# A change to a kernel

A Trainium2 kernel in raw Bass. Each change is traced through the code before it is run; then its result is given, and at the end why.

## The inputs

From the reference program:

~~~python
kernel_name = 'mk_conv_preact_d1_conv_nhwc128_6d1b78'
_drawn_inputs = setup_inputs
def setup_inputs(seed: int = 0):
    np.random.seed(seed)
    _w = jnp.asarray
    def _rec_inputs():
        import jax
        import jax.numpy as jnp
        _gk = jax.random.key(seed)
        x = -0.000125 + 0.9999 * jax.random.normal(jax.random.fold_in(_gk, 1), (16, 64, 256, 128), jnp.float32)
        return x
    x = _rec_inputs()
    def _L0_conv_setup():
        import jax, jax.numpy as jnp
        import numpy as np
        NUM_HEAD = 2
        key = jax.random.key(seed)
        k1, k2, k3 = jax.random.split(key, 3)
        B, G, L, C = (16, 64, 256, 128)
        x = jax.random.normal(k1, (B, G, L, C), dtype=jnp.float32)
        W_qkv = jax.random.normal(k2, (3 * C, C), dtype=jnp.float32) * C ** (-0.5)
        b_qkv = jax.random.normal(k3, (3 * C,), dtype=jnp.float32) * 0.02
        return {'x': x, 'W_qkv': W_qkv, 'b_qkv': b_qkv}
    _L0_conv_all = _L0_conv_setup()
    _L0_conv_in = {k: v for k, v in _L0_conv_all.items() if k in ('W_qkv', 'b_qkv', )}
    del _L0_conv_all
    return {
        "x": x,
        "L0_conv_W_qkv": _L0_conv_in["W_qkv"],
        "L0_conv_b_qkv": _L0_conv_in["b_qkv"],
    }
def setup_inputs(seed=0):
    import zlib
    import numpy as np
    out = dict(_drawn_inputs(seed))
    spreads = {}
    factors = {}
    for name, (base, spread) in spreads.items():
        noise = np.random.default_rng([zlib.crc32(name.encode()), seed]).standard_normal(out[name].shape)
        drawn = base * np.exp(spread * noise) if base else spread * noise
        out[name] = jnp.asarray(drawn.astype(out[name].dtype))
    for name, factor in factors.items():
        out[name] = (out[name] * factor).astype(out[name].dtype)
    return out
~~~

## The kernel

This version passes the check below. Lines that stand in the diff are not repeated here, as marked.

~~~python
import math
from contextlib import ExitStack
import concourse.bass as bass
from concourse import mybir
F32 = mybir.dt.float32
F32R = mybir.dt.float32r
F16 = mybir.dt.float16
I32 = mybir.dt.int32
ALU = mybir.AluOpType
ACT = mybir.ActivationFunctionType
AX = mybir.AxisListType
P = 128
UNROLL = 4
P_SCALE = 2.0 ** 15
V_TOP = 2.0 ** 14
EPS = 1e-5
def groupnorm_attention(nc: bass.Bass, x: bass.AP, w: bass.AP, b: bass.AP, out: bass.AP):
    IMAGES, ROWS, TOK, C = x.shape
    HEADS, GROUPS = 2, 32
    HC = C // HEADS
    GC = C // GROUPS
    J = TOK // P
    BLOCKS = IMAGES * ROWS
    LAST = BLOCKS - 1
    SCALE = 1.0 / math.sqrt(C)
# ... lines 26 to 42 stand in the diff
        def bank(name):
            return ctx.enter_context(nc.psum_tensor(name, [P, 512], F32))
        def sem(name):
# ... lines 46 to 78 stand in the diff
        st = sb("st", [P, 6, GROUPS])
        dev = sb("dev", [P, GROUPS, 2])
        wide = sb("wide", [P, 2, GROUPS, GC])
        norm = sb("norm", [P, 2, 2])
        mean_of = sb("mean_of", [P, P])
        var_of = sb("var_of", [P, P])
# ... lines 85 to 118 stand in the diff
        stat_mm = sem("stat_mm")
        w_loaded = sem("w_loaded")
# ... lines 121 to 150 stand in the diff
                sp.dma_start(b_in[:, t:t + 1], b[t * P:(t + 1) * P].rearrange("(d a) -> d a", a=1)).then_inc(w_loaded, 16)
# ... lines 152 to 300 stand in the diff
                if part == 0:
                    pe.wait_ge(stat_step, n + MEANS_READY)
                    pe.matmul(o_bank[:, STAT_AT:STAT_AT + GROUPS], mean_of[:, :], st[:, 0, :],
                              start=True, stop=True).then_inc(stat_mm, 1)
                elif part == 1:
                    pe.wait_ge(stat_step, n + SQUARES_READY)
                    pe.matmul(o_bank[:, STAT_AT:STAT_AT + GROUPS], var_of[:, :], st[:, 3, :], start=True, stop=True)
                    pe.transpose(o_bank[:, STAT_AT + GROUPS:STAT_AT + GROUPS + P],
                                 wide[:, 0, :, :].rearrange("p g c -> p (g c)"), ident[:, :]).then_inc(stat_mm, 1)
                else:
# ... lines 311 to 433 stand in the diff
                             ).then_inc(bn_done, 1)
            def measure_first(part, group):
                ins = dve.bn_stats(first_bn[:, group, 2 * part:2 * part + 2, :].rearrange("p a b -> p (a b)"),
                                   image[:, 0, part * LB:(part + 1) * LB, :].rearrange(
                                       "p r (j c) -> p (r j) c", j=J)[:, :, group * GC:(group + 1) * GC])
                if part == LOADS - 1:
                    ins.then_inc(bn_done, 1)
            def statistics(n, images, par, k, parts, bn, dev):
                if k > 1:
                    dve.wait_ge(stat_step, n + (k - 1))
                if k == 1:
                    dve.wait_ge(bn_done, (images + 1) * GROUPS)
                    ins = dve.tensor_reduce(st[:, 0, :], bn[:, :, :, 1], AX.X, ALU.add)
                elif k == 2:
                    dve.wait_ge(stat_mm, images * 3 + 1)
                    ins = dve.tensor_scalar(st[:, 1, :], o_bank[:, STAT_AT:STAT_AT + GROUPS], 2.0 / parts, None, ALU.mult)
                elif k == 3:
                    ins = dve.tensor_tensor(dev[:, :, :], bn[:, :, :, 1],
                                            st[:, 1, :].unsqueeze(2).broadcast_to([P, GROUPS, parts]), ALU.subtract)
                elif k == 4:
                    ins = dve.tensor_tensor(dev[:, :, :], dev[:, :, :], dev[:, :, :], ALU.mult)
                elif k == 5:
                    ins = dve.scalar_tensor_tensor(out=dev[:, :, :], in0=dev[:, :, :], scalar=HALF_COUNT * 2.0 / parts,
                                                   in1=bn[:, :, :, 2], op0=ALU.mult, op1=ALU.add)
                elif k == 6:
                    ins = dve.tensor_reduce(st[:, 3, :], dev[:, :, :], AX.X, ALU.add)
                elif k == 7:
                    ins = dve.tensor_scalar(wide[:, 0, :, :], st[:, 1, :].unsqueeze(2).broadcast_to([P, GROUPS, GC]),
                                            -1.0, None, ALU.mult)
                elif k == 8:
                    dve.wait_ge(stat_mm, images * 3 + 2)
                    ins = dve.tensor_scalar(st[:, 4, :], o_bank[:, STAT_AT:STAT_AT + GROUPS], EPS, None, ALU.add)
                elif k == 9:
                    ins = dve.tensor_copy(norm[:, par, 0:1], o_bank[:, STAT_AT + GROUPS:STAT_AT + GROUPS + 1])
                elif k == 10:
                    ins = dve.tensor_scalar(st[:, 2, :].bitcast(I32), st[:, 4, :].bitcast(I32), 1, None,
                                            ALU.logical_shift_right)
                elif k == 11:
                    ins = dve.tensor_scalar(st[:, 5, :].bitcast(I32), st[:, 2, :].bitcast(I32), -1.0,
                                            float(0x5F3759DF), ALU.mult, ALU.add)
                elif k in (12, 15, 18):
                    ins = dve.tensor_tensor(st[:, 2, :], st[:, 5, :], st[:, 5, :], ALU.mult)
                elif k in (13, 16, 19):
                    ins = dve.scalar_tensor_tensor(out=st[:, 2, :], in0=st[:, 2, :], scalar=-0.5,
                                                   in1=st[:, 4, :], op0=ALU.mult, op1=ALU.mult)
                elif k in (14, 17, 20):
                    ins = dve.scalar_tensor_tensor(out=st[:, 5, :], in0=st[:, 2, :], scalar=1.5,
                                                   in1=st[:, 5, :], op0=ALU.add, op1=ALU.mult)
                elif k == 21:
                    ins = dve.tensor_copy(wide[:, 1, :, :], st[:, 5, :].unsqueeze(2).broadcast_to([P, GROUPS, GC]))
# ... lines 484 to 497 stand in the diff
                n[0] += 1
# ... lines 499 to 527 stand in the diff
                    measure_first(part, group)
# ... lines 529 to 587 stand in the diff
            pool.wait_ge(const_done, 3)
            pool.affine_select(out=ident[:, :], in_=ident[:, :], compare_op=ALU.not_equal, fill=1.0, base=0,
                               pattern=[[-1, P]], channel_multiplier=1).then_inc(const_done, 1)
# ... lines 591 to 601 stand in the diff
    import numpy as _np
    import concourse.bacc as _bacc
    from concourse import mybir as _mybir
    from concourse.bass_utils import run_bass_kernel_spmd as _run
    nc = _bacc.Bacc("TRN2", target_bir_lowering=False, num_devices=1)
    arrays, args = {}, []
    for name in _INS:
        a = _np.ascontiguousarray(inputs[name])
        arrays[f"in_{name}_dram"] = a
        args.append(nc.dram_tensor(f"in_{name}_dram", a.shape, _mybir.dt.from_np(a.dtype), kind="ExternalInput").ap())
    shape = inputs["x"].shape
    args.append(nc.dram_tensor("out_0_dram", shape, _mybir.dt.float32, kind="ExternalOutput").ap())
    groupnorm_attention(nc, *args)
    r = _run(nc, [arrays], core_ids=[0])
    return r.results[0]["out_0_dram"]
~~~

## The check

Each version is built for the chip and then run in the instruction-level simulator with its race detector on. The run must end, and the outputs must be finite and agree with the reference within bounds. A version can fail by a data race, a semaphore race, a deadlock, NaN or inf, wrong values, a read of memory that it has not written, or a refusal by the build. The simulator fills memory that was never written with NaN and refuses most reads of bytes that still belong to an earlier tile.

## Change 1, to the kernel above

~~~diff
--- before.py
+++ after.py
@@ -26,17 +26,18 @@
     NORM_COUNT = ROWS * TOK * GC
     HALF_COUNT = ROWS * J * GC // 2
     assert C == P and J == 2 and ROWS * J * GC == 512 and BLOCKS % UNROLL == 0
-    PAIRS = ROWS // 2
     FINISH = 12
     STATS_FROM = ROWS - FINISH - GROUPS
     assert STATS_FROM % UNROLL == 0 and FINISH % UNROLL == 0
     X_AHEAD = 2
-    MEASURE = "measure"
+    MEASURE, LOAD = "measure", "load"
     LOADS = 4
-    assert LOADS * UNROLL <= STATS_FROM
     LB = ROWS // LOADS
+    SETTLE = UNROLL
+    assert SETTLE + LOADS * UNROLL <= STATS_FROM
+    QK, PAIR = HEADS * J * TOK, HEADS * J * J
     x_img = x.rearrange("n r (p j) c -> n p r (j c)", j=J)
-    out_pairs = out.rearrange("n (k r) (p j) c -> (n k) p r (j c)", r=2, j=J)
+    out_rows = out.rearrange("n r (p j) c -> (n r) p (j c)", j=J)
     with ExitStack() as ctx:
         def sb(name, shape, dt=F32):
             return ctx.enter_context(nc.sbuf_tensor(name, shape, dt))
@@ -46,33 +47,31 @@
             return ctx.enter_context(nc.semaphore(name))
         image = sb("image", [P, 2, ROWS, J * C])
         x_ring = sb("x_ring", [P, 4, J * C])
-        xb_ring = sb("xb_ring", [P, 4, J * C])
         y_ring = sb("y_ring", [P, 4, J * C])
-        xc_hi = sb("xc_hi", [P, 2, TOK], F32R)
-        xc_lo = sb("xc_lo", [P, 2, TOK], F32R)
-        qk_hi = sb("qk_hi", [P, 2, 2, TOK], F32R)
-        qk_lo = sb("qk_lo", [P, 2, 2, TOK], F32R)
-        prob = sb("prob", [P, 2, HEADS, J, TOK])
-        p_hi = sb("p_hi", [P, 2, HEADS, J * TOK], F16)
-        p_lo = sb("p_lo", [P, 2, HEADS, J * TOK], F16)
-        v_full = sb("v_full", [P, 2, J, HEADS, HC])
+        xc = sb("xc", [P, 4, TOK])
+        qk = sb("qk", [P, 2, 2, TOK])
+        prob = sb("prob", [P, 2, QK])
+        p_hi = sb("p_hi", [P, 2, QK], F16)
+        p_lo = sb("p_lo", [P, 2, QK], F16)
+        pt_hi = sb("pt_hi", [P, 4, PAIR, P], F16)
+        pt_lo = sb("pt_lo", [P, 4, PAIR, P], F16)
         v_hi = sb("v_hi", [P, 4, J, HEADS, HC + 1], F16)
         v_lo = sb("v_lo", [P, 4, J, HEADS, HC + 1], F16)
         neg_max = sb("neg_max", [P, 2, HEADS, J])
         rsum = sb("rsum", [P, 2, J * HEADS])
         o_norm = sb("o_norm", [P, 2, J * HEADS, HC])
-        o_back = sb("o_back", [P, 2, J * HEADS * HC])
         ident = sb("ident", [P, P])
         w_in = sb("w_in", [P, 3, C])
         b_in = sb("b_in", [P, 3])
         w_t = sb("w_t", [P, 3, C])
-        w_norm = sb("w_norm", [P, 3, C])
-        w_hi = sb("w_hi", [P, 2, 3, C], F32R)
-        w_lo = sb("w_lo", [P, 2, 3, C], F32R)
-        v_bound = sb("v_bound", [P, 4])
+        w_norm = sb("w_norm", [P, 2, 3, C])
+        bound = sb("bound", [P, 3])
+        v_scale = sb("v_scale", [P, 4])
         spread = sb("spread", [P, 2, P])
-        v_back = sb("v_back", [P, J, C])
-        v_bias = sb("v_bias", [P, J, C])
+        vb_row = sb("vb_row", [P, C])
+        vb_hi = sb("vb_hi", [P, C], F16)
+        vb_split = sb("vb_split", [P, C], F16)
+        half_ones = sb("half_ones", [P, P], F16)
         bn = sb("bn", [P, GROUPS, 2, 3])
         first_bn = sb("first_bn", [P, GROUPS, 2 * LOADS, 3])
         first_dev = sb("first_dev", [P, GROUPS, 2 * LOADS])
@@ -85,34 +84,30 @@
         xt_bank = bank("xt_bank")
         qk_bank = bank("qk_bank")
         v_bank = bank("v_bank")
-        s_bank = [bank(f"s_bank{h}") for h in range(HEADS)]
-        t_bank = [bank(f"t_bank{h}") for h in range(HEADS)]
+        s_bank = [[bank(f"s_bank{m}{h}") for h in range(HEADS)] for m in range(2)]
         o_bank = bank("o_bank")
         o_view = o_bank[:, 0:J * HEADS * (HC + 1)].rearrange("p (a c) -> p a c", c=HC + 1)
         first_in = [sem(f"first_in{i}") for i in range(LOADS)]
         loaded = [sem(f"loaded{i}") for i in range(2)]
         ring_in = [sem(f"ring_in{i}") for i in range(2)]
         stored = [sem(f"stored{i}") for i in range(2)]
+        hi_in = [sem(f"hi_in{i}") for i in range(2)]
+        lo_in = [sem(f"lo_in{i}") for i in range(2)]
         xt_done = sem("xt_done")
-        xhi_done = sem("xhi_done")
-        xlo_done = sem("xlo_done")
-        xb_done = sem("xb_done")
+        xc_done = sem("xc_done")
         qk_done = sem("qk_done")
-        qkhi_done = sem("qkhi_done")
-        qklo_done = sem("qklo_done")
+        qkc_done = sem("qkc_done")
         v_done = sem("v_done")
         vhi_done = sem("vhi_done")
         vlo_done = sem("vlo_done")
         s_done = sem("s_done")
         max_done = [sem(f"max_done{h}") for h in range(HEADS)]
-        exp_done = [sem(f"exp_done{h}") for h in range(HEADS)]
-        t_done = [sem(f"t_done{h}") for h in range(HEADS)]
-        phi_done = [sem(f"phi_done{h}") for h in range(HEADS)]
-        plo_done = [sem(f"plo_done{h}") for h in range(HEADS)]
+        exp_done = sem("exp_done")
+        phi_done = sem("phi_done")
+        plo_done = sem("plo_done")
         pv_done = sem("pv_done")
         rsum_done = sem("rsum_done")
         o_done = sem("o_done")
-        back_done = sem("back_done")
         y_done = sem("y_done")
         bn_done = sem("bn_done")
         stat_step = sem("stat_step")
@@ -121,30 +116,95 @@
         const_done = sem("const_done")
         setup_dve = sem("setup_dve")
         setup_pe = sem("setup_pe")
-        STAT_STEPS = 25
+        STAT_STEPS = 23
         MEANS_READY, SQUARES_READY, RSTD_READY = 1, 7, 21
         STAT_AT = J * HEADS * (HC + 1)
         STAT_MM_AT = (0, 2, 6)
         STAT_OPS_AT = {0: ((1,),), 1: ((2,), (3,), (4,), (5,)), 2: ((6,), (7,)), 3: ((8, 9), (10,), (11,), (12,)),
                        4: ((13,), (14,), (15,), (16,)), 5: ((17,), (18,), (19,), (20,)), 6: ((21,),),
-                       7: ((22,), (23,), (24,), (25,))}
+                       7: ((22,), (23,))}
         block = ctx.enter_context(nc.Block())
         def known_below(base, n):
             return isinstance(base, int) and base < n
+        def landed(base, v):
+            return base * 8 + 16 * (v // 2 + 1)
+        def apart(eng):
+            eng.wait_ge(w_loaded, 64)
+        def schedule(eng, order, share=None):
+            def step(base, first_row, u, par, row=None, what=None):
+                def run(lead, stage, *head):
+                    v = u + lead
+                    if isinstance(base, int) and not 0 <= base + v <= LAST:
+                        return
+                    if row is None:
+                        at = (par, first_row + v)
+                    else:
+                        at = (par if 0 <= row + lead < ROWS else 1 - par, (row + lead) % ROWS)
+                    stage(*head, base, v, at)
+                def next_image(place):
+                    if what is not None and (place == MEASURE) == (what[0] == MEASURE):
+                        share(base, u, par, what, place)
+                order(run, next_image)
+            def run_image(img, par, first, last):
+                g = img * ROWS
+                start = SETTLE
+                if first:
+                    start = 2 * UNROLL
+                    for i in range(-2 * UNROLL, start):
+                        step(i // UNROLL * UNROLL, i // UNROLL * UNROLL, i % UNROLL, par, None,
+                             (LOAD, img + 1, 0) if i == UNROLL else None)
+                else:
+                    for i in range(SETTLE):
+                        step(g + i // UNROLL * UNROLL, 0, i % UNROLL, par, i)
+                with eng.Fori(0, (STATS_FROM - start) // UNROLL) as t:
+                    for u in range(UNROLL):
+                        step(t * UNROLL + g + start, t * UNROLL + start, u, par, None,
+                             (LOAD, img + 1, t + (start - SETTLE) // UNROLL) if u == 0 and not last else None)
+                with eng.Fori(0, GROUPS // UNROLL) as t:
+                    for u in range(UNROLL):
+                        step(t * UNROLL + g + STATS_FROM, t * UNROLL + STATS_FROM, u, par, None,
+                             None if last else (MEASURE, img + 1, t * UNROLL + u))
+                for i in range(FINISH):
+                    row = ROWS - FINISH + i
+                    step(g + row // UNROLL * UNROLL, 0, row % UNROLL, par, row,
+                         None if last else ("finish", img + 1, i))
+                if last:
+                    for i in range(2 * UNROLL):
+                        step(g + ROWS + i // UNROLL * UNROLL, 0, i % UNROLL, par, ROWS + i)
+            run_image(0, 0, True, False)
+            with eng.Fori(0, IMAGES // 2 - 1) as q:
+                for s in range(2):
+                    run_image(q * 2 + (1 + s), 1 - s, False, False)
+            run_image(IMAGES - 1, (IMAGES - 1) % 2, False, True)
         @block.sync
         def _(sp):
-            def load_image(img, part, parity):
-                rows = bass.ds(part * LB, LB)
-                sp.dma_start(image[:, parity, rows, :], x_img[img, :, rows, :]).then_inc(loaded[parity], 16)
-            def refill(g0, row0, parity, k):
-                if not known_below(g0, UNROLL):
-                    sp.wait_ge(xt_done, g0 + (2 * k + 2 - 4))
-                    sp.wait_ge(xb_done, g0 + (2 * k + 2 - 4))
-                sp.dma_start(x_ring[:, 2 * k:2 * k + 2, :],
-                             image[:, parity, bass.ds(row0 + 2 * k, 2), :]).then_inc(ring_in[k], 16)
-            def store(g0, pair0, k):
-                sp.wait_ge(y_done, g0 + (2 * k + 2))
-                sp.dma_start(out_pairs[bass.ds(pair0 + k, 1)].rearrange("a p r c -> (a p) r c"),
+            def refill(base, v, at):
+                par, row = at
+                if v % 2:
+                    return
+                k = v % 4 // 2
+                if known_below(base, 2 - v):
+                    sp.wait_ge(first_in[0], 16)
+                if not known_below(base, 4 - v):
+                    sp.wait_ge(xt_done, base + (v - 2))
+                sp.dma_start(x_ring[:, 2 * k:2 * k + 2, :], image[:, par, bass.ds(row, 2), :]).then_inc(ring_in[k], 16)
+            def transpose_high(base, v, at):
+                if not known_below(base, 4 - v):
+                    sp.wait_ge(pv_done, base + (v - 3))
+                    apart(sp)
+                sp.wait_ge(phi_done, base + (v + 1))
+                apart(sp)
+                sp.dma_start_transpose(pt_hi[:, v % 4, :, :], p_hi[:, v % 2, :]).then_inc(hi_in[v % 2], 16)
+            def transpose_low(base, v, at):
+                sp.wait_ge(plo_done, base + (v + 1))
+                apart(sp)
+                sp.dma_start_transpose(pt_lo[:, v % 4, :, :], p_lo[:, v % 2, :]).then_inc(lo_in[v % 2], 16)
+            def store(base, v, at):
+                if v % 2:
+                    return
+                k = v % 4 // 2
+                sp.wait_ge(y_done, base + (v + 2))
+                sp.dma_start(out_rows[bass.ds(base + v, 2)].rearrange("r p c -> p r c"),
                              y_ring[:, 2 * k:2 * k + 2, :]).then_inc(stored[k], 16)
             sp.dma_start(w_in[:, :, :], w.rearrange("(t d) c -> d t c", d=P)).then_inc(w_loaded, 16)
             for t in range(3):
@@ -152,149 +212,65 @@
             for part in range(LOADS):
                 sp.dma_start(image[:, 0, part * LB:(part + 1) * LB, :],
                              x_img[0, :, part * LB:(part + 1) * LB, :]).then_inc(first_in[part], 16)
-            def run_image(img, par, is_first, is_last):
-                g = img * ROWS
-                if is_first:
-                    sp.wait_ge(first_in[0], 16)
-                    assert 2 * UNROLL <= LB
-                    refill(0, 0, par, 0)
-                    refill(0, 0, par, 1)
-                def loop(t):
-                    for k in range(2):
-                        refill(t * UNROLL + g + UNROLL, t * UNROLL + UNROLL, par, k)
-                        if not known_below(t, 1) or not is_first:
-                            store(t * UNROLL + g - UNROLL, t * 2 + img * PAIRS - 2, k)
-                loop(0)
-                start = 1
-                if not is_last:
-                    if not is_first:
-                        for k in range(2):
-                            sp.wait_ge(ring_in[k], 4 * g)
-                    load_image(img + 1, 0, 1 - par)
-                    with sp.Fori(start, LOADS) as t:
-                        loop(t)
-                        load_image(img + 1, t, 1 - par)
-                    start = LOADS
-                with sp.Fori(0, ROWS // UNROLL - 1 - start) as t:
-                    loop(t + start)
-                for k in range(2):
-                    if not is_last:
-                        refill(g + ROWS, 0, 1 - par, k)
-                    store(g + (ROWS - 2 * UNROLL), img * PAIRS + (PAIRS - 4), k)
-                if is_last:
-                    for k in range(2):
-                        store(g + (ROWS - UNROLL), img * PAIRS + (PAIRS - 2), k)
-            run_image(0, 0, True, False)
-            with sp.Fori(0, IMAGES // 2 - 1) as q:
-                for s in range(2):
-                    run_image(q * 2 + (1 + s), 1 - s, False, False)
-            run_image(IMAGES - 1, (IMAGES - 1) % 2, False, True)
+            def order(run, next_image):
+                run(-2, transpose_low)
+                run(+5, refill)
+                run(-6, store)
+                run(-1, transpose_high)
+            schedule(sp, order)
             for k in range(2):
                 sp.wait_ge(stored[k], 16 * BLOCKS // 4)
-        def schedule(eng, order, share=None):
-            def step(base, u, par, row=None, what=None):
-                def run(lead, stage, *head):
-                    v = u + lead
-                    if isinstance(base, int) and not 0 <= base + v <= LAST:
-                        return
-                    stage(*head, base, v, par if row is None or 0 <= row + lead < ROWS else 1 - par)
-                def next_image(place):
-                    if what is not None and (place == MEASURE) == (what[0] == MEASURE):
-                        share(base, u, par, what, place)
-                order(run, next_image)
-            def run_image(img, par, first, last):
-                g = img * ROWS
-                start = 0
-                if first:
-                    start = 2 * UNROLL
-                    for i in range(-UNROLL, start):
-                        step(i // UNROLL * UNROLL, i % UNROLL, par)
-                with eng.Fori(0, (STATS_FROM - start) // UNROLL) as t:
-                    for u in range(UNROLL):
-                        step(t * UNROLL + g + start, u, par)
-                with eng.Fori(0, GROUPS // UNROLL) as t:
-                    for u in range(UNROLL):
-                        step(t * UNROLL + g + STATS_FROM, u, par, None,
-                             None if last else (MEASURE, img + 1, t * UNROLL + u))
-                for i in range(FINISH):
-                    row = ROWS - FINISH + i
-                    step(g + row // UNROLL * UNROLL, row % UNROLL, par, row, None if last else ("finish", img + 1, i))
-                if last:
-                    for u in range(UNROLL):
-                        step(g + ROWS, u, par)
-            run_image(0, 0, True, False)
-            with eng.Fori(0, IMAGES // 2 - 1) as q:
-                for s in range(2):
-                    run_image(q * 2 + (1 + s), 1 - s, False, False)
-            run_image(IMAGES - 1, (IMAGES - 1) % 2, False, True)
-        def split(base, v):
-            return base + v // UNROLL * UNROLL, v % UNROLL
         @block.tensor
         def _(pe):
-            def x_transpose(base, v, par):
-                g, m = split(base, v)
-                pe.wait_ge(ring_in[m // 2], 4 * g + 16)
+            def x_transpose(base, v, at):
+                m = v % 4
+                pe.wait_ge(ring_in[m // 2], base * 4 + 16 * (v // 4 + 1))
                 if not known_below(base, 1 - v):
-                    pe.wait_ge(xlo_done, base + v)
+                    pe.wait_ge(xc_done, base + v)
                 for j in range(J):
                     mm = pe.transpose(xt_bank[:, j * P:(j + 1) * P], x_ring[:, m, j * C:(j + 1) * C], ident[:, :])
                 mm.then_inc(xt_done, 1)
-            def project_qk(base, v, par):
-                pe.wait_ge(xlo_done, base + (v + 1))
+            def project_qk(base, v, at):
+                pe.wait_ge(xc_done, base + (v + 1))
                 if not known_below(base, 1 - v):
-                    pe.wait_ge(qklo_done, base + v)
-                m = v % 2
+                    pe.wait_ge(qkc_done, base + v)
                 for t in range(2):
-                    o = qk_bank[:, t * TOK:(t + 1) * TOK]
-                    pe.matmul(o, w_lo[:, par, t, :], xc_hi[:, m, :], start=True, stop=False)
-                    pe.matmul(o, w_hi[:, par, t, :], xc_lo[:, m, :], start=False, stop=False)
-                    mm = pe.matmul(o, w_hi[:, par, t, :], xc_hi[:, m, :], start=False, stop=True)
+                    mm = pe.matmul(qk_bank[:, t * TOK:(t + 1) * TOK], w_norm[:, at[0], t, :], xc[:, v % 4, :],
+                                   start=True, stop=True)
                 mm.then_inc(qk_done, 1)
-            def project_v(base, v, par):
+            def project_v(base, v, at):
                 if not known_below(base, 1 - v):
-                    pe.wait_ge(vhi_done, base + v)
-                m = v % 2
+                    pe.wait_ge(vlo_done, base + v)
+                pe.matmul(v_bank[:, 0:J * C], half_ones[:, :], vb_split[:, :].unsqueeze(1).broadcast_to([P, J, C]),
+                          start=True, stop=False)
                 for j in range(J):
-                    o = v_bank[:, j * C:(j + 1) * C]
-                    c = slice(j * P, (j + 1) * P)
-                    pe.matmul(o, xc_lo[:, m, c], w_hi[:, par, 2, :], start=True, stop=False)
-                    pe.matmul(o, xc_hi[:, m, c], w_lo[:, par, 2, :], start=False, stop=False)
-                    mm = pe.matmul(o, xc_hi[:, m, c], w_hi[:, par, 2, :], start=False, stop=True)
+                    mm = pe.matmul(v_bank[:, j * C:(j + 1) * C], xc[:, v % 4, j * P:(j + 1) * P],
+                                   w_norm[:, at[0], 2, :], start=False, stop=(j == J - 1))
                 mm.then_inc(v_done, 1)
-            def scores(base, v, par):
-                pe.wait_ge(qklo_done, base + (v + 1))
-                if not known_below(base, 1 - v):
-                    for h in range(HEADS):
-                        pe.wait_ge(exp_done[h], base + v)
+            def scores(base, v, at):
+                pe.wait_ge(qkc_done, base + (v + 1))
+                if not known_below(base, 2 - v):
+                    pe.wait_ge(exp_done, base + (v - 1))
                 m = v % 2
                 for a in range(J):
-                    for n, (q, k) in enumerate(((qk_lo, qk_hi), (qk_hi, qk_lo), (qk_hi, qk_hi))):
-                        for h in range(HEADS):
-                            c = slice(h * HC, (h + 1) * HC)
-                            mm = pe.matmul(s_bank[h][:, a * TOK:(a + 1) * TOK], q[c, m, 0, a * P:(a + 1) * P],
-                                           k[c, m, 1, :], start=(n == 0), stop=(n == 2))
+                    for h in range(HEADS):
+                        c = slice(h * HC, (h + 1) * HC)
+                        mm = pe.matmul(s_bank[m][h][:, a * TOK:(a + 1) * TOK], qk[c, m, 0, a * P:(a + 1) * P],
+                                       qk[c, m, 1, :], start=True, stop=True)
                 mm.then_inc(s_done, 1)
-            def p_transpose(h, base, v, par):
-                pe.wait_ge(exp_done[h], base + (v + 1))
-                if not known_below(base, 1 - v):
-                    pe.wait_ge(plo_done[h], base + v)
-                for j in range(J):
-                    for a in range(J):
-                        mm = pe.transpose(t_bank[h][:, j * TOK + a * P:j * TOK + (a + 1) * P],
-                                          prob[:, v % 2, h, a, j * P:(j + 1) * P], ident[:, :])
-                mm.then_inc(t_done[h], 1)
-            def values(base, v, par):
+            def values(base, v, at):
+                pe.wait_ge(hi_in[v % 2], landed(base, v))
+                pe.wait_ge(lo_in[v % 2], landed(base, v))
                 pe.wait_ge(vlo_done, base + (v + 1))
                 if not known_below(base, 1 - v):
                     pe.wait_ge(o_done, base + v)
-                m = v % 2
+                m = v % 4
                 for h in range(HEADS):
-                    pe.wait_ge(plo_done[h], base + (v + 1))
                     for a in range(J):
                         for j in range(J):
-                            c = slice(j * TOK + a * P, j * TOK + (a + 1) * P)
-                            for n, (pp, vv) in enumerate(((p_lo, v_hi), (p_hi, v_lo), (p_hi, v_hi))):
-                                mm = pe.matmul(o_view[:, a * HEADS + h, :], pp[:, m, h, c], vv[:, v % 4, j, h, :],
+                            i = (h * J + a) * J + j
+                            for n, (pp, vv) in enumerate(((pt_lo, v_hi), (pt_hi, v_lo), (pt_hi, v_hi))):
+                                mm = pe.matmul(o_view[:, a * HEADS + h, :], pp[:, m, i, :], vv[:, m, j, h, :],
                                                start=(j == 0 and n == 0), stop=(j == J - 1 and n == 2))
                 mm.then_inc(pv_done, 1)
             def statistics(n, part):
@@ -311,123 +287,112 @@
                     pe.wait_ge(stat_step, n + RSTD_READY)
                     pe.transpose(o_bank[:, STAT_AT:STAT_AT + P],
                                  wide[:, 1, :, :].rearrange("p g c -> p (g c)"), ident[:, :]).then_inc(stat_mm, 1)
-            pe.wait_ge(const_done, 12)
-            pe.wait_ge(setup_dve, 9)
+            pe.wait_ge(const_done, 13)
+            pe.wait_ge(setup_dve, 5)
             for t in range(3):
-                pe.transpose(s_bank[0][:, t * P:(t + 1) * P], w_in[:, t, :], ident[:, :])
+                pe.transpose(s_bank[0][0][:, t * P:(t + 1) * P], w_in[:, t, :], ident[:, :])
             for i in range(2):
-                mm = pe.transpose(s_bank[1][:, i * P:(i + 1) * P], spread[:, i, :], ident[:, :])
+                mm = pe.transpose(s_bank[0][1][:, i * P:(i + 1) * P], spread[:, i, :], ident[:, :])
             mm.then_inc(setup_pe, 1)
             for part in range(3):
                 statistics(0, part)
             pe.wait_ge(stat_step, STAT_STEPS)
-            def share(base, u, par, what, pos):
-                if what[2] in STAT_MM_AT:
-                    pe.wait_ge(o_done, base + (u - 2))
+            def share(base, u, par, what, place):
+                if what[0] == "finish" and what[2] in STAT_MM_AT:
+                    pe.wait_ge(o_done, base + (u - 3))
                     statistics(what[1] * STAT_STEPS, STAT_MM_AT.index(what[2]))
             def order(run, next_image):
+                run(0, scores)
                 run(+1, project_qk)
-                run(-1, p_transpose, 0)
-                run(0, scores)
-                run(-1, p_transpose, 1)
-                run(+1, project_v)
+                run(0, project_v)
                 next_image(0)
-                run(-2, values)
+                run(-3, values)
                 run(+3, x_transpose)
             schedule(pe, order, share)
         @block.scalar
         def _(act):
-            def x_high(base, v, par):
-                m = v % 2
+            def x_copy(base, v, at):
                 act.wait_ge(xt_done, base + (v + 1))
-                if not known_below(base, 2 - v):
-                    act.wait_ge(v_done, base + (v - 1))
-                act.activation(xc_hi[:, m, :], xt_bank[:, 0:TOK], ACT.Identity,
-                               bias=norm[:, par, 0:1]).then_inc(xhi_done, 1)
-            def qk_high(base, v, par):
-                m = v % 2
+                if not known_below(base, 4 - v):
+                    act.wait_ge(v_done, base + (v - 3))
+                act.activation(xc[:, v % 4, :], xt_bank[:, 0:TOK], ACT.Identity,
+                               bias=norm[:, at[0], 0:1]).then_inc(xc_done, 1)
+            def qk_copy(base, v, at):
                 act.wait_ge(qk_done, base + (v + 1))
                 if not known_below(base, 2 - v):
                     act.wait_ge(s_done, base + (v - 1))
                 for t in range(2):
-                    ins = act.activation(qk_hi[:, m, t, :], qk_bank[:, t * TOK:(t + 1) * TOK], ACT.Identity,
+                    ins = act.activation(qk[:, v % 2, t, :], qk_bank[:, t * TOK:(t + 1) * TOK], ACT.Identity,
                                          bias=b_in[:, t:t + 1])
-                ins.then_inc(qkhi_done, 1)
-            def v_high(base, v, par):
+                ins.then_inc(qkc_done, 1)
+            def v_high(base, v, at):
                 act.wait_ge(v_done, base + (v + 1))
                 if not known_below(base, 4 - v):
                     act.wait_ge(pv_done, base + (v - 3))
-                bank_view = v_bank[:, 0:J * C].rearrange("p (j h c) -> p j h c", j=J, h=HEADS)
-                if not known_below(base, 2 - v):
-                    act.wait_ge(vlo_done, base + (v - 1))
-                act.activation(v_full[:, v % 2, :, :, :], bank_view, ACT.Copy)
-                act.activation(v_hi[:, v % 4, :, :, 0:HC], bank_view, ACT.Copy).then_inc(vhi_done, 1)
-            def exponent(h, base, v, par):
+                act.activation(v_hi[:, v % 4, :, :, 0:HC],
+                               v_bank[:, 0:J * C].rearrange("p (j h c) -> p j h c", j=J, h=HEADS),
+                               ACT.Copy).then_inc(vhi_done, 1)
+            def exponent(h, base, v, at):
                 m = v % 2
                 act.wait_ge(max_done[h], base + (v + 1))
-                if not known_below(base, 2 - v):
-                    act.wait_ge(t_done[h], base + (v - 1))
+                if h == 0 and not known_below(base, 2 - v):
+                    act.wait_ge(plo_done, base + (v - 1))
                 for a in range(J):
-                    ins = act.activation(prob[:, m, h, a, :], s_bank[h][:, a * TOK:(a + 1) * TOK], ACT.Exp,
+                    c = (h * J + a) * TOK
+                    ins = act.activation(prob[:, m, c:c + TOK], s_bank[m][h][:, a * TOK:(a + 1) * TOK], ACT.Exp,
                                          bias=neg_max[:, m, h, a:a + 1])
-                ins.then_inc(exp_done[h], 1)
-            def p_high(h, base, v, par):
-                act.wait_ge(t_done[h], base + (v + 1))
-                if not known_below(base, 2 - v):
-                    act.wait_ge(pv_done, base + (v - 1))
-                act.activation(p_hi[:, v % 2, h, :], t_bank[h][:, :], ACT.Copy,
-                               scale=P_SCALE).then_inc(phi_done[h], 1)
-            act.wait_ge(setup_dve, 13)
-            def share(base, u, par, what, pos):
-                if what[2] == FINISH - X_AHEAD:
+                if h == HEADS - 1:
+                    ins.then_inc(exp_done, 1)
+            act.wait_ge(setup_dve, 16)
+            def share(base, u, par, what, place):
+                if what[0] == LOAD:
+                    part = what[2]
+                    if not isinstance(what[1], int) or what[1] > 1:
+                        act.wait_ge(y_done, (what[1] - 1) * ROWS)
+                    rows = bass.ds(part * LB, LB)
+                    act.dma_start(image[:, 1 - par, rows, :], x_img[what[1], :, rows, :]).then_inc(loaded[1 - par], 16)
+                elif what[0] == "finish" and what[2] == FINISH - X_AHEAD:
                     act.wait_ge(stat_step, (what[1] + 1) * STAT_STEPS)
             def order(run, next_image):
                 next_image(0)
-                run(+2, x_high)
-                run(+1, qk_high)
+                run(-1, exponent, 0)
+                run(-1, exponent, 1)
+                run(+2, x_copy)
+                run(+1, qk_copy)
                 run(0, v_high)
-                run(-1, p_high, 0)
-                run(-1, p_high, 1)
-                run(0, exponent, 0)
-                run(0, exponent, 1)
             schedule(act, order, share)
         @block.vector
         def _(dve):
-            def x_low(base, v, par):
-                m = v % 2
-                dve.wait_ge(xhi_done, base + (v + 1))
-                dve.scalar_tensor_tensor(out=xc_lo[:, m, :], in0=xt_bank[:, 0:TOK], scalar=norm[:, par, 0:1],
-                                         in1=xc_hi[:, m, :].bitcast(F32), op0=ALU.add,
-                                         op1=ALU.subtract).then_inc(xlo_done, 1)
-            def qk_low(base, v, par):
-                m = v % 2
-                dve.wait_ge(qkhi_done, base + (v + 1))
-                for t in range(2):
-                    ins = dve.scalar_tensor_tensor(out=qk_lo[:, m, t, :], in0=qk_bank[:, t * TOK:(t + 1) * TOK],
-                                                   scalar=b_in[:, t:t + 1], in1=qk_hi[:, m, t, :].bitcast(F32),
-                                                   op0=ALU.add, op1=ALU.subtract)
-                ins.then_inc(qklo_done, 1)
-            def row_max(h, base, v, par):
+            def row_max(h, base, v, at):
                 m = v % 2
                 dve.wait_ge(s_done, base + (v + 1))
-                dve.tensor_reduce(neg_max[:, m, h, :], s_bank[h][:, :].rearrange("p (a k) -> p a k", a=J),
+                if not known_below(base, 2 - v):
+                    dve.wait_ge(exp_done, base + (v - 1))
+                dve.tensor_reduce(neg_max[:, m, h, :], s_bank[m][h][:, :].rearrange("p (a k) -> p a k", a=J),
                                   AX.X, ALU.max, negate=True).then_inc(max_done[h], 1)
-            def p_low(h, base, v, par):
-                dve.wait_ge(phi_done[h], base + (v + 1))
-                dve.scalar_tensor_tensor(out=p_lo[:, v % 2, h, :], in0=t_bank[h][:, :], scalar=P_SCALE,
-                                         in1=p_hi[:, v % 2, h, :], op0=ALU.mult,
-                                         op1=ALU.subtract).then_inc(plo_done[h], 1)
-            def sums(base, v, par):
+            def p_low(base, v, at):
+                dve.wait_ge(phi_done, base + (v + 1))
+                if not known_below(base, 2 - v):
+                    dve.wait_ge(lo_in[v % 2], landed(base, v - 2))
+                dve.scalar_tensor_tensor(out=p_lo[:, v % 2, :], in0=prob[:, v % 2, :], scalar=P_SCALE,
+                                         in1=p_hi[:, v % 2, :], op0=ALU.mult,
+                                         op1=ALU.subtract).then_inc(plo_done, 1)
+            def v_low(base, v, at):
+                dve.wait_ge(vhi_done, base + (v + 1))
+                dve.tensor_tensor(v_lo[:, v % 4, :, :, 0:HC],
+                                  v_bank[:, 0:J * C].rearrange("p (j h c) -> p j h c", j=J, h=HEADS),
+                                  v_hi[:, v % 4, :, :, 0:HC], ALU.subtract).then_inc(vlo_done, 1)
+            def sums(base, v, at):
                 dve.wait_ge(pv_done, base + (v + 1))
                 dve.reciprocal(rsum[:, v % 2, :], o_view[:, :, HC]).then_inc(rsum_done, 1)
-            def divide(base, v, par):
+            def divide(base, v, at):
                 m = v % 2
                 dve.wait_ge(rsum_done, base + (v + 1))
                 if not known_below(base, 2 - v):
-                    dve.wait_ge(back_done, base + (v - 1))
-                dve.tensor_tensor(o_norm[:, m, :, :], o_view[:, :, 0:HC],
-                                  rsum[:, m, :].unsqueeze(2).broadcast_to([P, J * HEADS, HC]),
-                                  ALU.mult).then_inc(o_done, 1)
+                    dve.wait_ge(y_done, base + (v - 1))
+                dve.scalar_tensor_tensor(out=o_norm[:, m, :, :], in0=o_view[:, :, 0:HC], scalar=v_scale[:, 2:3],
+                                         in1=rsum[:, m, :].unsqueeze(2).broadcast_to([P, J * HEADS, HC]),
+                                         op0=ALU.mult, op1=ALU.mult).then_inc(o_done, 1)
             def measure(group, par):
                 dve.bn_stats(bn[:, bass.ds(group, 1), :, :].rearrange("p g a b -> p (g a b)"),
                              image[:, par, :, :].rearrange("p r (j c) -> p (r j) c", j=J)[:, :, bass.ds(group * GC, GC)]
@@ -484,14 +449,9 @@
                 elif k == 22:
                     dve.wait_ge(stat_mm, images * 3 + 3)
                     ins = dve.tensor_copy(norm[:, par, 1:2], o_bank[:, STAT_AT:STAT_AT + 1])
-                elif k == 23:
-                    ins = dve.tensor_scalar(w_norm[:, :, :], w_t[:, :, :], norm[:, par, 1:2], None, ALU.mult)
-                elif k == 24:
-                    ins = dve.tensor_copy(w_hi[:, par, :, :], w_norm[:, :, :])
                 else:
                     assert k == STAT_STEPS
-                    ins = dve.tensor_tensor(w_lo[:, par, :, :], w_norm[:, :, :], w_hi[:, par, :, :].bitcast(F32),
-                                            ALU.subtract)
+                    ins = dve.tensor_scalar(w_norm[:, par, :, :], w_t[:, :, :], norm[:, par, 1:2], None, ALU.mult)
                 ins.then_inc(stat_step, 1)
             n = [0]
             def chain(ins):
@@ -499,29 +459,29 @@
                 ins.then_inc(setup_dve, 1)
                 dve.wait_ge(setup_dve, n[0])
             dve.wait_ge(w_loaded, 64)
-            dve.tensor_reduce(v_bound[:, 0:1], w_in[:, 2, :], AX.X, ALU.add, apply_absolute_value=True)\
-                .then_inc(setup_dve, 1)
-            n[0] += 1
             chain(dve.tensor_scalar(w_in[:, 0, :], w_in[:, 0, :], SCALE, None, ALU.mult))
-            chain(dve.tensor_scalar(v_bound[:, 1:2], v_bound[:, 0:1], math.sqrt(NORM_COUNT), 2.0 ** -60,
-                                    ALU.mult, ALU.max))
-            chain(dve.tensor_scalar(v_bound[:, 2:3].bitcast(I32), v_bound[:, 1:2].bitcast(I32), 0x7F800000, None,
-                                    ALU.bitwise_and))
-            chain(dve.tensor_scalar(v_bound[:, 2:3], v_bound[:, 2:3], 1.0 / V_TOP, None, ALU.mult))
-            chain(dve.reciprocal(v_bound[:, 3:4], v_bound[:, 2:3]))
-            chain(dve.tensor_scalar(w_in[:, 2, :], w_in[:, 2, :], v_bound[:, 3:4], None, ALU.mult))
+            dve.tensor_reduce(bound[:, 0:1], w_in[:, 2, :], AX.X, ALU.add, apply_absolute_value=True)
+            chain(dve.tensor_reduce(bound[:, 1:2], b_in[:, 2:3], AX.X, ALU.add, apply_absolute_value=True))
+            chain(dve.tensor_scalar(bound[:, 2:3], bound[:, 0:1], math.sqrt(NORM_COUNT), bound[:, 1:2],
+                                    ALU.mult, ALU.add))
             dve.wait_ge(const_done, 4)
-            chain(dve.tensor_scalar(spread[:, 0, :], mean_of[:, :], 0.0, v_bound[:, 2:3], ALU.mult, ALU.add))
+            chain(dve.tensor_scalar(spread[:, 0, :], mean_of[:, :], 0.0, bound[:, 2:3], ALU.mult, ALU.add))
             chain(dve.tensor_scalar(spread[:, 1, :], mean_of[:, :], 0.0, b_in[:, 2:3], ALU.mult, ALU.add))
             dve.wait_ge(setup_pe, 1)
-            chain(dve.tensor_copy(w_t[:, :, :], s_bank[0][:, 0:3 * P].rearrange("p (t c) -> p t c", t=3)))
-            for j in range(J):
-                chain(dve.tensor_copy(v_back[:, j, :], s_bank[1][:, 0:P]))
-            dve.tensor_scalar(b_in[:, 0:1], b_in[:, 0:1], SCALE, None, ALU.mult).then_inc(setup_dve, 1)
-            n[0] += 1
-            for j in range(J):
-                chain(dve.tensor_copy(v_bias[:, j, :], s_bank[1][:, P:2 * P]))
-            assert n[0] == 15
+            chain(dve.tensor_reduce(v_scale[:, 0:1], s_bank[0][1][:, 0:P], AX.X, ALU.max))
+            chain(dve.tensor_scalar(v_scale[:, 0:1], v_scale[:, 0:1], 2.0 ** -60, None, ALU.max))
+            chain(dve.tensor_scalar(v_scale[:, 1:2].bitcast(I32), v_scale[:, 0:1].bitcast(I32), 0x7F800000, None,
+                                    ALU.bitwise_and))
+            chain(dve.tensor_scalar(v_scale[:, 2:3], v_scale[:, 1:2], 1.0 / V_TOP, None, ALU.mult))
+            chain(dve.reciprocal(v_scale[:, 3:4], v_scale[:, 2:3]))
+            chain(dve.tensor_copy(w_t[:, 0:2, :], s_bank[0][0][:, 0:2 * P].rearrange("p (t c) -> p t c", t=2)))
+            chain(dve.tensor_scalar(w_t[:, 2, :], s_bank[0][0][:, 2 * P:3 * P], v_scale[:, 3:4], None, ALU.mult))
+            chain(dve.tensor_scalar(vb_row[:, :], s_bank[0][1][:, P:2 * P], v_scale[:, 3:4], None, ALU.mult))
+            chain(dve.tensor_copy(vb_hi[:, :], vb_row[:, :]))
+            chain(dve.tensor_tensor(vb_split[:, :], vb_row[:, :], vb_hi[:, :], ALU.subtract))
+            chain(dve.tensor_scalar(b_in[:, 0:1], b_in[:, 0:1], SCALE, None, ALU.mult))
+            chain(dve.tensor_copy(vb_split[0:P // 2, :], vb_hi[0:P // 2, :]))
+            assert n[0] == 17
             for part in range(LOADS):
                 dve.wait_ge(first_in[part], 16)
                 for group in range(GROUPS):
@@ -529,59 +489,50 @@
             for k in range(1, STAT_STEPS + 1):
                 statistics(0, 0, 0, k, 2 * LOADS, first_bn, first_dev)
             dve.wait_ge(stat_step, STAT_STEPS)
-            def share(base, u, par, what, pos):
+            def share(base, u, par, what, place):
                 if what[0] == MEASURE:
                     if u == 0:
                         dve.wait_ge(loaded[1 - par], (what[1] - 1 + par) * (8 * LOADS)
                                     + (1 - par) * (16 * LOADS))
                     measure(what[2], 1 - par)
-                else:
+                elif what[0] == "finish":
                     ops = STAT_OPS_AT.get(what[2], ())
-                    if pos < len(ops):
-                        for k in ops[pos]:
+                    if place < len(ops):
+                        for k in ops[place]:
                             statistics(what[1] * STAT_STEPS, what[1], 1 - par, k, 2, bn, dev)
-                    elif pos == 0 and what[2] == FINISH - X_AHEAD:
+                    elif place == 0 and what[2] == FINISH - X_AHEAD:
                         dve.wait_ge(stat_step, (what[1] + 1) * STAT_STEPS)
             def order(run, next_image):
                 next_image(0)
-                run(-2, p_low, 1)
+                run(-4, sums)
+                run(-2, p_low)
                 next_image(1)
-                run(+2, x_low)
-                run(-3, divide)
-                run(+1, qk_low)
+                run(-4, divide)
+                run(-1, v_low)
                 next_image(2)
                 run(0, row_max, 0)
                 run(0, row_max, 1)
                 next_image(3)
-                run(-1, p_low, 0)
                 next_image(MEASURE)
-                run(-2, sums)
             schedule(dve, order, share)
         @block.gpsimd
         def _(pool):
-            def v_low(base, v, par):
-                m = v % 2
-                pool.wait_ge(vhi_done, base + (v + 1))
-                pool.tensor_tensor(v_lo[:, v % 4, :, :, 0:HC], v_full[:, m, :, :, :], v_hi[:, v % 4, :, :, 0:HC],
-                                   ALU.subtract).then_inc(vlo_done, 1)
-            def add_bias(base, v, par):
-                g, m = split(base, v)
-                pool.wait_ge(ring_in[m // 2], 4 * g + 16)
+            def p_high(base, v, at):
+                pool.wait_ge(exp_done, base + (v + 1))
+                if not known_below(base, 2 - v):
+                    pool.wait_ge(hi_in[v % 2], landed(base, v - 2))
+                    pool.wait_ge(plo_done, base + (v - 1))
+                apart(pool)
+                pool.tensor_scalar(p_hi[:, v % 2, :], prob[:, v % 2, :], P_SCALE, 1.0, ALU.mult,
+                                   ALU.mult).then_inc(phi_done, 1)
+            def finish(base, v, at):
+                par, row = at
+                m = v % 4
+                pool.wait_ge(o_done, base + (v + 1))
                 if not known_below(base, 4 - v):
-                    pool.wait_ge(y_done, base + (v - 3))
-                pool.tensor_tensor(xb_ring[:, m, :], x_ring[:, m, :],
-                                   v_bias[:, :, :].rearrange("p j c -> p (j c)"), ALU.add).then_inc(xb_done, 1)
-            def finish(base, v, par):
-                g, m = split(base, v)
-                pool.wait_ge(o_done, base + (v + 1))
-                pool.tensor_tensor(o_back[:, v % 2, :], o_norm[:, v % 2, :, :].rearrange("p a c -> p (a c)"),
-                                   v_back[:, :, :].rearrange("p j c -> p (j c)"), ALU.mult).then_inc(back_done, 1)
-                pool.wait_ge(back_done, base + (v + 1))
-                pool.wait_ge(xb_done, base + (v + 1))
-                if not known_below(base, 4 - v):
-                    pool.wait_ge(stored[m // 2], 4 * g)
-                pool.tensor_tensor(y_ring[:, m, :], xb_ring[:, m, :], o_back[:, v % 2, :],
-                                   ALU.add).then_inc(y_done, 1)
+                    pool.wait_ge(stored[m // 2], base * 4 + 16 * (v // 4))
+                pool.tensor_tensor(y_ring[:, m, :], image[:, par, bass.ds(row, 1), :].rearrange("p a c -> p (a c)"),
+                                   o_norm[:, v % 2, :, :].rearrange("p a c -> p (a c)"), ALU.add).then_inc(y_done, 1)
             pool.memset(ident[:, :], 0.0).then_inc(const_done, 1)
             pool.memset(mean_of[:, :], 1.0 / (2 * P)).then_inc(const_done, 1)
             pool.memset(var_of[:, :], 1.0 / NORM_COUNT).then_inc(const_done, 1)
@@ -591,11 +542,10 @@
             for m in range(4):
                 pool.memset(v_hi[:, m, :, :, HC:HC + 1], 1.0).then_inc(const_done, 1)
                 pool.memset(v_lo[:, m, :, :, HC:HC + 1], 0.0).then_inc(const_done, 1)
-            pool.wait_ge(setup_dve, 15)
+            pool.memset(half_ones[:, :], 2.0 / P).then_inc(const_done, 1)
             def order(run, next_image):
-                run(-2, v_low)
-                run(0, add_bias)
-                run(-3, finish)
+                run(-4, finish)
+                run(-1, p_high)
             schedule(pool, order)
 _INS = ["x", "L0_conv_W_qkv", "L0_conv_b_qkv"]
 def kernel(**inputs):
~~~

### Trace

1. Hunks in order.
- Constants: `LOAD`, `SETTLE = 4`, `QK = 1024`, `PAIR = 8`, `out_rows`.
- SBUF: the hi/lo splits of x, qk and w go. New are `xc` (4 slots), `qk`, fp16 `pt_hi`/`pt_lo`, `w_norm` per parity, `bound`, `v_scale`, `vb_*`, `half_ones`.
- PSUM: `s_bank[m][h]` takes four banks, `t_bank` goes, eight in total. New semaphores `hi_in`, `lo_in`, `xc_done`, `qkc_done`; `exp_done`, `phi_done`, `plo_done` become single.
- `STAT_STEPS = 23`; `schedule` is shared with SP, which issues refills, stores and `dma_start_transpose`.
- PE: plain fp32 projections, a bias matmul into `v_bank`, new leads.
- ACT: `x_copy`, `qk_copy`, `exponent`, image loads.
- DVE: `p_low`, `v_low`, `divide` with `v_scale`, new setup chain.
- Pool: `p_high`, `finish` reading `image`, `half_ones` memset.

2. Counts against constants. `STATS_FROM` = 64−12−32 = 20, and 4+16 ≤ 20 holds. For image 0, part 0 loads at i = 4; the loop runs (20−8)/4 = 3 trips with part t+1 = 1..3. Later images run 4 trips, parts 0..3. Pool increments before the schedule: 3+1+8+1 = 13, equal to `wait_ge(const_done, 13)`. Setup increments: 1 (SCALE), 2, 3, 4, 5 (spreads), then twelve more, 17, equal to the assert. PE needs 5, the second `spread` write. ACT waits 16, the scaling of `b_in[:, 0:1]`. Statistics steps 1..23 all appear in `STAT_OPS_AT`.

3. SBUF per partition, in KiB: `image` 128, two rings 8, `xc` 4, `qk` 4, `prob` 8, `p_hi`/`p_lo` 8, `pt_*` 16, `v_*` about 2, `o_norm` 2, weights 6, statistics and constants about 13. The total is near 199, below the roughly 208 usable in the Trainium skill, SBUF — State Buffer.

4. Is the unchained reduce ordered? `dve.tensor_reduce(bound[:, 0:1], ...)` carries no increment; the next reduce increments to 2, and the reader follows `wait_ge(setup_dve, 2)`. DVE's queue is strict FIFO, and one DVE op plus a wait stand between writer and reader. Step 3 of the chain therefore reads a finished `bound`. `vb_split` is complete at 17; PE's first `project_v` follows `wait_ge(stat_step, 23)`, which DVE raises only after waiting for 17.

5. Ring refill. v odd u+5: block b = 0 at i = −5 waits `first_in[0]`. Blocks up to 15 come from part 0. Block 16 waits `xt_done ≥ 14`, which follows the first statistics and so all `first_in`. Overwrite of slots of b−4, b−3 waits `xt_done ≥ b−2`. Reader value for b = 6: k = 1, base 0, v = 6 gives 16·2 = 32, the second refill on `ring_in[1]`. Can a later refill meet the same wait? It needs `xt_done ≥ 8`, after block 6's transpose. Next-image rows at row 59 follow DVE's measure through `xt_done`/`xc_done` chains that pass row 51's `loaded` wait.

6. `landed`. base·8+16(v//2+1) = 16(b//2+1): b = 0→16, b = 3→32, b = 1023→8192. With v = −1, base 4: 32+0 = 32 for b = 3, agreeing. Transpose b+2 on `hi_in[b%2]` needs `phi_done ≥ b+3`; `p_high(b+2)` first waits `landed(b)`, so one DMA per semaphore is in flight. Could `hi_in` advance two increments past PE's wait for block b? Transpose b+2 waits `pv_done ≥ b−1` only, so it may land before PE waits for 16(b//2+1); that wait is still met only by the ordered first increment. All transposes come from SP, a single stream, so the wait between two transposing streams that the Trainium skill, DMA: Bandwidth & Descriptors, requires does not arise. Dtype is fp16, destination SBUF, slot offsets 2 KiB.

7. Transposed layout. `p_hi[:, m, :]` column (h·J+a)·256 + j·128 + k goes to `pt[k, i, q]` with i = (h·J+a)·J+j, the index `values` uses. The builder's handling of a [128,1024]→[128,8,128] transpose is not printed. `pt_lo` slot reuse: `transpose_low(b)` at step b+2 follows `transpose_high(b)` on SP; `transpose_high(b)` at step b+1 already waited `pv_done ≥ b−3`.

8. `prob`, `p_hi`, `p_lo`. `exponent(0,b)` waits `plo_done ≥ b−1`; `p_low(b−2)` itself waited `phi_done ≥ b−1`, so both readers of slot b%2 are done. `p_high(b)` waits the transpose and `p_low` of b−2. `p_low(b)` waits `lo_in` of b−2. Pool touches only SBUF. `s_bank[m]`: `scores(b)` waits `exp_done ≥ b−1`, which follows both maxima of b−2.

9. `v_bank`. The bias matmul has `start=True` over columns 0:256 on all quadrants and sets those bits; both j matmuls use `start=False` and add. Per the Trainium skill, PSUM — Partial Sum Buffer, only one `first_mm` is issued, so nothing clears a live group. Value: (2/128)(64·hi+64·lo) = hi+lo. `v_low(b)` reads after `vhi_done ≥ b+1`, so ACT and DVE never overlap on the bank; `project_v(b+1)` waits `vlo_done ≥ b+1`. `v_lo` slot reuse rides on `v_high`'s `pv_done ≥ b−3`. `project_v(b)` reads `xc` after `project_qk(b)` waited `xc_done`.

10. `o_bank` statistics. At step r, PE waits `o_done ≥ r−3`: divide(r−4), the last values block issued. `values(r−3)` then writes while DVE might read statistics? Finish 0 (row 52): DVE reads k=2 at its step 53, before `sums(49)`, while PE's `values(49)` writes columns 0:260 of the same bank, ordered by `o_done ≥ 49` only. Bytes are disjoint (260 onward), but the bank is shared. In the passing code DVE k=2 at step 53 likewise preceded `sums`... there `values(50)` ran in PE step 52 and `sums(50)` sat at the end of DVE step 52, so k=2 followed `pv_done ≥ 51`. Now `sums(49)` runs in step 53 after `next_image(0)`. Nothing orders k=2 (`stat_mm` only) against `values(49)`, which PE issues straight after the statistics matmul: its waits `o_done ≥ 49`, `hi_in`, `lo_in`, `vlo_done` are all raised in DVE step 52 or earlier. DVE's last op of step 52 waits `s_done ≥ 53`, raised before that matmul. So PE's write and DVE's read of `o_bank` are unordered. The same holds for k=8, 9 (DVE step 55, `values(51)`) and k=22 (step 59, `values(55)`).

11. Deadlock check. `divide(b)` at DVE b+4 waits `y_done ≥ b−1` (Pool step b+2); `values(b)` at PE b+3 needs `transpose_low(b)` at SP b+2. ACT's load waits `y_done ≥ g` at row 4, met by Pool at row 3. Stores at step b+6 reach b = 1022 in the tail (step 1028 < 1032). No cycle appears.

12. Weighing. Counts, slots and numerics close. The open finding is step 10: a PE write and a DVE read in one PSUM bank with no semaphore between them, first at rows 52–53 of image 0, on every schedule as an ordering gap. Whether the detector reports disjoint columns of one bank is the main uncertainty; a build refusal of the transpose shape would come earlier but rests on unseen behaviour. The forecast is a bank conflict on `o_bank`.

Verdict before the run: it fails with a data race (chance of passing: 22 in 100).

### Result

The version failed with a data race.

~~~text
PsumBankConflict: PSUM bank conflict (core 0): DVE READ(o_bank) and the earlier PE WRITE(o_bank) both use PSUM bank 7, partitions 0-31, and nothing orders them: the earlier instruction is PE instruction #1799 and engine DVE is only synchronized with PE instructions through #1775.
Prior Instruction I-2511 :  PE Matmult out=[dt.float32@o_bank_set+195:[[512, 128], [1, 65]]] in=[dt.float16@v_hi_set+455:[[1040, 128], [1, 65]], dt.float16@pt_hi_set+1920:[[4096, 128], [1, 128]]] start_tensor_calc=False stop_tensor_calc=True tile_size=(128, 128) tile_position=(0, 0)  update:S[pv_done]++1
Current Instruction I-9644 : DVE TensorScalarPtr wait:S[stat_mm]>=4 out=[dt.float32@st_set+32:[[192, 128], [1, 32]]] in=[dt.float32@o_bank_set+260:[[512, 128], [1, 32]], 1] op0=AluOpType.mult reverse0=False op1=AluOpType.bypass reverse1=False apply_transpose=False is_tensor_scalar_addr=False is_scalar_tensor_tensor=False is_tensor_tensor_scan=False negate_second_output=False  update:S[stat_step]++1
~~~

## Trying a fix

Step 10 found it. PE #1799 is the last matmul of `values(49)`; #1775, 24 earlier, is the statistics matmul behind `stat_mm>=4`, and I-9644 is k=2. Statistics reads need `pv_done` first: `sums` supplies it, so moving it ahead covers k=2, 8, 9 and 22 together.

~~~diff
--- before.py
+++ after.py
@@ -504,6 +504,6 @@
                         dve.wait_ge(stat_step, (what[1] + 1) * STAT_STEPS)
             def order(run, next_image):
+                run(-4, sums)
                 next_image(0)
-                run(-4, sums)
                 run(-2, p_low)
                 next_image(1)
~~~

At DVE step r, `sums(r-4)` waits for `values(r-4)`, issued in PE step r-1, so the place-0 reads follow it. The next values block waits for `divide(r-4)`, which stays behind those reads. The new wait adds no cycle: it needs only PE step r-1. Counts and space are unchanged. The remaining risk is a fault past row 53, at the image change or in the tail, or wrong values. Chance of passing: 85 in 100.

The patched version passed the check.

The run confirms the ordering in the simulator; the patched version was not run on a chip. The patch cures the fault. It gives up the overlap of the `values` block with the place-0 statistics that touch only SBUF, k=1, 6, 13, 17 and 21, which now also follow `sums`. The race at k=8, 9 and 22 was never reported before the patch, so their need rests on the code.

## Why change 1 failed

The rule comes from the message and from the PSUM page cited in step 9: two engines must be ordered per bank × quadrant, even on disjoint columns. Before the change, `run(-2, sums)` closed DVE's step and waited for the `values` block issued behind the statistics matmul, which protected the read at the start of the next step.

A chip would be harmed whenever the two accesses overlap: that page reports `PSUM_COLLISION` and mostly wrong read data (not run here).

The trace in hindsight. The forecast was right, and step 10 decided it.

False steps:
- Step 3, "`v_*` about 2": 2 × 2080 bytes, about 4 KiB. Its "statistics and constants about 13" is also off: the printed tensors add up to about 10.6 KiB. The two errors nearly cancel, so the total near 199 stands.
- Step 5, "row 51's `loaded` wait": it stands under `if u == 0`, rows 20, 24, …, 48. Its "v odd" is also wrong as written: `refill` returns on odd v and issues its DMA on even v = u+5, that is on odd u.
- Step 10, "all raised in DVE step 52 or earlier": `hi_in` and `lo_in` are raised by SP's transpose DMAs.

Step 7 rested on unprinted builder behaviour. The results settle both doubts of step 12: the build accepted the transpose, and disjoint columns of one bank are reported.

To carry over. When stages are reordered or given new leads and one PSUM bank holds two kinds of data, check each access of that bank by one engine against the accesses of the other engines in the same quadrants. Here the pair was a DVE read and the PE writes issued just after its producer. A neighbouring stage's wait may have been the only ordering, and disjoint columns do not protect it.
